# A change to a kernel

A Trainium2 kernel in raw Bass. Each change is traced through the code before it is run; then its result is given, and at the end why.

## The inputs

From the reference program:

~~~python
kernel_name = 'mk_sandwich_d1_jaxref_r8_84cd4a'
~~~

The reference program's inputs, by name, type and shape:

~~~text
L0_attn_x: float32 [8, 512, 128]
L0_attn_norm_g: float32 [128]
L0_attn_norm_b: float32 [128]
L0_attn_Wq: float32 [128, 1024]
L0_attn_Wkv: float32 [128, 2048]
L0_attn_q_scale: float32 [64]
L0_attn_k_scale: float32 [64]
L0_attn_null_kv: float32 [16, 4, 64]
L0_attn_Wout: float32 [1024, 128]
L0_ffn_weight: float32 [128, 128]
L0_ffn_bias: float32 [128]
~~~

## The kernel

This version passes the check below. Parts that the changes do not touch are left out, as marked.

~~~python
from contextlib import ExitStack
import concourse.bass as bass
from concourse import mybir
F32 = mybir.dt.float32
F32R = mybir.dt.float32r
ALU = mybir.AluOpType
ACT = mybir.ActivationFunctionType
AX = mybir.AxisListType
B, N, DIM = 8, 512, 128
H, DH, NNULL = 16, 64, 2
PAIRS = H // 2
TT = N // 128
KT = (N + NNULL + 127) // 128
KCOLS = KT * 128
GROUP = 16
PAD = 2 * KT + (KT - 1) * (128 // GROUP - 1)
MAX_ROW = PAD
SCALE = 8.0
KEYS = N + NNULL
BOUND = 64.0
DIST = 384 + N + NNULL
EPS = 1e-5
Q0 = [max(0, 128 * kt - NNULL) for kt in range(KT)]
QN = [N - q for q in Q0]
PCOL = [sum(QN[:kt]) for kt in range(KT)]
PW = sum(QN)
CHUNKS = [(0,), (1,), (2, 3, 4)]
NC = len(CHUNKS)
CW = [sum(QN[kt] for kt in c) for c in CHUNKS]
STEPS = range(PAIRS)
MIDDLE = {0: [("v0", 2)], 1: [("y", 0)], 2: [("v1", 0)], 3: [("v1", 2)], 4: [("v1", 4)], 5: [("xT", 1)], 6: [("xd", 0)],
          7: [("v0", 0)]}
LATE = {0: [("v0", 3)], 1: [("y", 1)], 2: [("v1", 1)], 3: [("v1", 3)], 4: [("xT", 0)], 6: [("f", 0)], 7: [("v0", 1)]}
END = {0: [("v0", 4)]}
def slot(table, u, first, last):
    uses = table.get(u, [])
    if first:
        uses = [("wd", 0) if k[0] == "xd" else k for k in uses if k[0] not in ("y", "f")]
    if last:
        uses = [k for k in uses if k[0] != "xT" and not (k[0] == "v0" and u == 7)]
    return uses
def group_of(u):
    return ("q", u + 2) if u % 2 == 0 else ("k", u + 3)
def step_of(what, v):
    return v - v % 2 - (2 if what == "q" else 3)
def bank_uses(first, last):
    a, b, c = [], [], []
    for u in STEPS:
# ... lines 49 to 59 left out
USES_PRO = [[("xT", 1), ("tok", 5), ("tok", 6), ("tok", 7)],
            [("null", 0), ("xT", 0)],
            [("kT", PAIRS), ("kT", PAIRS + 1), ("qT", PAIRS), ("v0", 0), ("v0", 1)]]
USES_TAIL = [[("xd", 0)], [("f", 0)], [("sum", PAIRS - 1)]]
TURN = 2
class Body:
    def __init__(self, b, first=False, last=False):
        self.b, self.first, self.last = b, first, last
        self.uses = bank_uses(first, last)
        if first:
            self.start, self.before = [len(u) for u in USES_PRO], USES_PRO
        else:
            self.start = [(b - 1) * len(loop) + (len(pro) + len(one)) for pro, one, loop in
                          zip(USES_PRO, bank_uses(True, False), bank_uses(False, False))]
            self.before = bank_uses(False, False)
        self.shift = PAIRS
    def _at(self, bank, key):
        if key in self.uses[bank]:
            return self.start[bank] + self.uses[bank].index(key)
        before = self.before[bank]
        return self.start[bank] - (len(before) - before.index((key[0], key[1] + self.shift)))
    def w(self, *key):
        bank = next(i for i, uses in enumerate(self.uses) if key in uses)
        return self._at(bank, key), bank
    def tok(self, u):
        return self._at(0, ("tok", u))
    def late(self, u):
        uses = [slot(LATE, s, self.first, self.last) + slot(END, s, self.first, self.last) for s in range(u)]
        return self.start[1] + sum(len(x) for x in uses)
    def n(self, *key):
        return self._at(TURN, key)
    def place(self, table, u):
        return slot(table, u, self.first, self.last)
    def ahead(self, v):
        return v < PAIRS or not self.last
    def behind(self, v):
        return v >= 0 or not self.first
    def pair(self, v):
        return self.b * PAIRS + v
class Prologue(Body):
    def __init__(self):
        self.b, self.first, self.last = -1, False, False
        self.uses, self.start = USES_PRO, [0] * 3
    def late(self, u):
        return len(USES_PRO[1])
class Tail(Body):
    def __init__(self):
        last = Body(B - 1, last=True)
        self.b, self.first, self.last = B - 1, False, True
        self.uses, self.before, self.shift = USES_TAIL, last.uses, 0
        self.start = [s + len(u) for s, u in zip(last.start, last.uses)]
def every_batch(eng, prologue, body, tail):
    prologue(Prologue())
    body(Body(0, first=True))
    with eng.Fori(1, B - 1) as b:
        body(Body(b))
    body(Body(B - 1, last=True))
    tail(Tail())
def wait_apart(eng, sem, value, carrier):
    eng.wait_ge(sem, value)
    if not isinstance(value, int):
        eng.sem_inc(carrier, 1)
DVE_STEPS_PRO, DVE_STEPS_FIRST, DVE_STEPS_LOOP = 20, 30, 58
def layer(nc, ins, out):
    (x, norm_g, norm_b, wq, wkv, q_scale, k_scale, null_kv, wout, weight, bias,
     c_ident, c_ones2, c_bias, c_krows, c_qrows, c_dist, c_slopes) = ins
    maxima = nc.dram_tensor("maxima", (B * PAIRS, 2, N), F32, kind="Internal").ap()
    with ExitStack() as ctx:
        def sb(name, shape, dt=F32):
            return ctx.enter_context(nc.sbuf_tensor(name, shape, dt))
        def split(name, shape):
            return [sb(f"{name}_{part}", shape, F32R) for part in ("hi", "lo")]
        def psum(name, shape):
            return ctx.enter_context(nc.psum_tensor(name, shape, F32))
        def sem(name):
            return ctx.enter_context(nc.semaphore(name))
# ... lines 136 to 139 left out
        w_q, w_k, w_v = (split(n, [128, H * DH]) for n in ("w_q", "w_k", "w_v"))
        wout_sb = sb("wout_sb", [128, PAIRS, DIM])
        wf_sb, wdT = sb("wf_sb", [128, 128]), sb("wdT", [128, 128])
# ... lines 143 to 151 left out
        var, lnv, rstd = sb("var", [128, TT]), sb("lnv", [128, TT]), sb("rstd", [128, TT])
        fstats, fmv = sb("fstats", [128, TT, 6]), sb("fmv", [128, TT, 2])
        fvar, flnv, frstd = sb("fvar", [128, TT]), sb("flnv", [128, TT]), sb("frstd", [128, TT])
        xln, xn = sb("xln", [128, TT, DIM]), sb("xn", [128, TT, DIM])
        xlnT = split("xlnT", [128, KCOLS])
# ... lines 157 to 161 left out
        v_sb = sb("v_sb", [128, KT, H * DH])
# ... lines 163 to 172 left out
        g_x, g_s, g_h, g_y = (sb(n, [128, N]) for n in ("g_x", "g_s", "g_h", "g_y"))
        scale_rows, large = sb("scale_rows", [1, 2 * DH]), sb("large", [1, 1])
        is_large = sb("is_large", [1, 1], mybir.dt.int32)
        def flat(t):
            return t[:].rearrange("p t d -> p (t d)")
        wd_sb, xd, xdT, xnT_f, out_sb = g_y[:, 0:128], g_y[:], flat(u_sb), flat(tmp), g_s
# ... lines 179 to 201 left out
        var_ready, rstd_ready, var_ln = sem("var_ready"), sem("rstd_ready"), sem("var_ln")
        fvar_ready, frstd_ready, fvar_ln = sem("fvar_ready"), sem("frstd_ready"), sem("fvar_ln")
        normed = sem("normed")
        xd_ready, out_ready = sem("xd_ready"), sem("out_ready")
        null_in, null_ln, null_r_ready = sem("null_in"), sem("null_ln"), sem("null_r_ready")
        wd_ready, null_ready = sem("wd_ready"), sem("null_ready")
# ... lines 208 to 222 left out
        S_LOADS = 8
        S_ROUNDS = B * PAIRS
        S_STEPS = 31
        def each_pair(eng, one):
            with eng.Fori(0, B) as b:
                with eng.Fori(0, PAIRS) as u:
                    one(b, u, b * PAIRS + u)
        def if_large(eng, search):
            eng.wait_ge(large_found, 1)
            flag = eng.value_load(is_large[0:1, 0:1])
            with eng.If(flag > 0):
                search()
            return flag
        N_CONST, N_LATE, N_ROWS = 8, 4, 6
        HALF = [slice(0, DH), slice(DH, 128)]
        BIAS = [slice(0, PAD + 1), slice(DH, DH + PAD + 1)]
# ... lines 239 to 243 left out
            def one(t, b):
                return t[bass.ds(b, 1)].rearrange("b p t d -> p (b t) d")
# ... lines 246 to 285 left out
            def store(b):
                sp.dma_start(one(out_t, b), out_sb[:].rearrange("p (t d) -> p t d", d=DIM)).then_inc(out_stored, 16)
            def load_x1(b):
                sp.dma_start(x1[:], one(x_t, b)).then_inc(x1_loaded, 16)
            def prologue(c):
                load_x1(0)
            def body(c):
                if not c.last:
                    sp.wait_ge(normed, c.b * 2 + 1)
                    sp.dma_start(x_in[:], one(x_t, c.b + 1)).then_inc(x_loaded, 16)
                if not c.first:
                    sp.wait_ge(out_ready, c.b)
                    store(c.b - 1)
                    load_x1(c.b)
            def tail(c):
                sp.wait_ge(out_ready, B)
                store(B - 1)
                sp.wait_ge(out_stored, 16 * B)
# ... lines 304 to 337 left out
            def add_first(c, u):
                if c.behind(u - 2):
                    pool.wait_ge(work_filled[TURN], c.n("sum", u - 2) + 1)
                for half in range(2):
                    p, a = probs[u % 2][half], added[u % 2][half]
                    pool.wait_ge(masked_early, c.pair(u) * 2 + half + 1)
                    pool.tensor_tensor(a[:], p[:, Q0[1]:N], p[:, PCOL[1]:PCOL[1] + QN[1]], ALU.add).then_inc(adding, 1)
            def add_rest(c, u):
                for half in range(2):
                    p, a = probs[u % 2][half], added[u % 2][half]
                    pool.wait_ge(masked, c.pair(u) * 2 + half + 1)
                    for kt in range(2, KT):
                        at = Q0[kt] - Q0[1]
                        pool.wait_ge(adding, c.pair(u) * 6 + half * 2 + kt)
                        pool.tensor_tensor(a[:, at:], a[:, at:], p[:, PCOL[kt]:PCOL[kt] + QN[kt]], ALU.add) \
                            .then_inc(adding if kt < KT - 1 else summed, 1)
            def search():
                pool.wait_ge(s_stored, S_ROUNDS * 32)
                pool.wait_ge(rows_in, 16 * N_ROWS)
            large_flag = if_large(pool, search)
            def set_rows(c, v):
                if not isinstance(c, Prologue):
                    wait_apart(pool, scored, (c.pair(v) - 1) * 2 * NC, pool_waited)
                with pool.If(large_flag > 0):
                    for half in range(2):
                        row = DH * half + MAX_ROW
                        pool.dma_start(q_rows[v % 2][row:row + 1, :], maxima[bass.ds(c.pair(v), 1), half]).then_inc(max_in, 16)
                    wait_apart(pool, max_in, c.pair(v) * 32 + 32, pool_waited)
                pool.sem_inc(rows_set, 1)
            def prologue(c):
                set_rows(c, PAIRS)
            def body(c):
                for u in STEPS:
                    if c.behind(u - 1):
                        mask(c, u - 1, 2)
                        add_rest(c, u - 1)
                    mask(c, u, 0)
                    if c.ahead(u + 1):
                        set_rows(c, u + 1)
                    mask(c, u, 1)
                    add_first(c, u)
            def tail(c):
                mask(c, PAIRS - 1, 2)
                add_rest(c, PAIRS - 1)
            every_batch(pool, prologue, body, tail)
        @block.scalar
        def _(act):
# ... lines 385 to 401 left out
            def exps(c, u, j):
                p0, v = PCOL[CHUNKS[j][0]], u % PAIRS
                for half in range(2):
                    k = (u * NC + j) * 2 + half
                    act.wait_ge(scored, c.b * (PAIRS * 2 * NC) + k + 1)
                    if j == 0 and half == 0 and c.behind(u - 2):
                        act.wait_ge(work_filled[TURN], c.n("sum", u - 2) + 1)
                    act.activation(probs[v % 2][half][:, p0:p0 + CW[j]], ps_scores[:, k % 4, 0:CW[j]], ACT.Exp,
                                   bias=key_bias[:, 2 * v + half:2 * v + half + 1]).then_inc(exped, 1)
            def squares(c, u):
                act.wait_ge(work_filled[0], c.tok(u) + 1)
                act.activation(sq[:], ps_work[:, 0:2, :], ACT.Square).then_inc(squared, 1)
            def roots(c, u):
                act.wait_ge(reduced, c.pair(u) + 4)
                act.activation(ln_ss[:], ss[:], ACT.Ln).then_inc(ss_ln, 1)
                act.wait_ge(ss_ln, c.pair(u) + 4)
                act.activation(r_tok[:], ln_ss[:], ACT.Exp, scale=-0.5).then_inc(rooted, 1)
            def root_sum(c, v):
                n = c.n("sum", v)
                act.wait_ge(work_filled[TURN], n + 1)
                act.activation(r_s[:], ps_work[:, TURN, :], ACT.Ln).then_inc(work_evacuated[TURN], 1)
                act.wait_ge(work_evacuated[TURN], n + 1)
                act.activation(r_s[:], r_s[:], ACT.Exp, scale=-1.0).then_inc(root_ready, 1)
            def high_q(c, v):
                act.wait_ge(work_filled[TURN], c.n("qT", v) + 1)
                if not isinstance(c, Prologue):
                    act.wait_ge(scored, (c.pair(v) - 1) * 2 * NC)
                act.activation(q_hi[v % 2][:], ps_work[:, TURN, :], ACT.Copy, scale=qk_scale[:, 0:1]).then_inc(q_high, 1)
            def high_k(c, v):
                act.wait_ge(work_filled[TURN], c.n("kT", v) + 1)
                act.activation(k_hi[:, v % PAIRS, NNULL:NNULL + N], ps_work[:, TURN, :], ACT.Copy).then_inc(k_high, 1)
            def rstd_of(ready, k, v, ln, ln_done, dst, done):
                act.wait_ge(ready, k + 1)
                act.activation(ln[:], v[:], ACT.Ln).then_inc(ln_done, 1)
                act.wait_ge(ln_done, k + 1)
                act.activation(dst[:], ln[:], ACT.Exp, scale=-0.5).then_inc(done, 1)
            def high_x(c, k):
                n, bank = c.w("xT", k)
                act.wait_ge(work_filled[bank], n + 1)
                if k == 0:
                    act.activation(xlnT[0][:, NNULL:NNULL + N], ps_work[:, bank, :], ACT.Copy).then_inc(x_high[0], 1)
                else:
                    act.activation(xnT_f, ps_work[:, bank, :], ACT.Identity, bias=b_sb[:, 0:1], scale=g_sb[:, 0:1]) \
                        .then_inc(work_evacuated[bank], 1)
                    act.wait_ge(work_evacuated[bank], n + 1)
                    act.activation(xnT[0][:], xnT_f, ACT.Copy).then_inc(x_high[1], 1)
            def evacuate_work(c, uses):
                for what, t in uses:
                    if what == "xT":
                        high_x(c, t)
                    if what in ("v0", "v1") and t > 0:
                        n, bank = c.w(what, t)
                        cols = slice(0, 512) if what == "v0" else slice(512, 1024)
                        act.wait_ge(work_filled[bank], n + 1)
                        act.activation(v_sb[:, t, cols], ps_work[:, bank, :], ACT.Copy).then_inc(work_evacuated[bank], 1)
            def split_weights(k, parts):
                act.wait_ge(weights_in[k], 16)
                act.activation(parts[0][:], w_in[:, k, :], ACT.Copy).then_inc(w_high, 1)
# ... lines 460 to 484 left out
                evacuate_work(c, [("v0", 1)])
            def body(c):
                for u in STEPS:
                    if c.behind(u - 1):
                        exps(c, u - 1, 2)
                    if c.ahead(u + 1):
                        high_q(c, u + 1)
                    if c.ahead(group_of(u)[1]):
                        squares(c, u)
                    exps(c, u, 0)
                    if c.ahead(group_of(u)[1]):
                        roots(c, u)
                    if c.ahead(u + 2):
                        high_k(c, u + 2)
                    exps(c, u, 1)
                    if c.behind(u - 1):
                        root_sum(c, u - 1)
                    evacuate_work(c, c.place(MIDDLE, u))
                    if u in (1, 2) and not c.last:
                        rstd_of(var_ready, (c.b + 1) * 2 + u - 1, var, lnv, var_ln, rstd, rstd_ready)
                    if u in (2, 3, 7) and not c.first:
                        rstd_of(fvar_ready, (c.b - 1) * 3 + (2, 3, 7).index(u), fvar, flnv, fvar_ln, frstd, frstd_ready)
                    if u == 4 and not c.last:
                        evacuate_work(c, c.place(LATE, u))
            def tail(c):
                exps(c, PAIRS - 1, 2)
                root_sum(c, PAIRS - 1)
                for k in range(3):
                    rstd_of(fvar_ready, (B - 1) * 3 + k, fvar, flnv, fvar_ln, frstd, frstd_ready)
            every_batch(act, prologue, body, tail)
        @block.tensor
        def _(pe):
            def search():
                def one_pair(b, u, i):
                    pe.wait_ge(s_turn, i + 1)
                    for k, src in enumerate((xln, xn)):
                        for t in range(TT):
                            mm = pe.transpose(ps_work[:, k, 128 * t:128 * t + 128], src[:, t, :], ident[:])
                    mm.then_inc(s_turned, 1)
                    pe.wait_ge(s_features, i + 1)
                    pe.matmul(ps_work[:, 0, :], s_wq, s_xnT, start=True, stop=True)
                    pe.matmul(ps_work[:, 1, :], s_wk, s_xT, start=True, stop=True).then_inc(s_projected, 1)
                    pe.wait_ge(s_squares, i + 1)
                    pe.matmul(ps_work[:, 2, :], ones2[:], s_qr, start=True, stop=True)
                    pe.matmul(ps_heads[:], ones2[:], s_kr[:, NNULL:NNULL + N], start=True, stop=True)
                    pe.matmul(ps_work[:, 0, 0:NNULL], ones2[:], s_kr[:, 0:NNULL], start=True, stop=True).then_inc(s_summed, 1)
                    pe.wait_ge(s_operands, i + 1)
                    for half in range(2):
                        for t in range(TT):
# ... lines 534 to 539 left out
                            pe.matmul(ps_scores[:, at + 1, 0:NNULL], q, s_k[HALF[half], N:N + NNULL],
                                      start=True, stop=True).then_inc(s_scored, 1)
                pe.wait_ge(consts_in, 16 * N_CONST)
                each_pair(pe, one_pair)
            if_large(pe, search)
            def use_work(c, *key):
                n, bank = c.w(*key)
                if not (isinstance(n, int) and n < 1):
                    pe.wait_ge(work_evacuated[bank], n)
                return ps_work[:, bank, :]
            def filled(c, *key):
                return work_filled[c.w(*key)[1]]
            def product(out_, a, b_):
                pe.matmul(out_, a[0], b_[0], start=True, stop=False)
                pe.matmul(out_, a[0], b_[1], start=False, stop=False)
                return pe.matmul(out_, a[1], b_[0], start=False, stop=True)
            def project(c, u):
# ... lines 557 to 559 left out
                if isinstance(c, Prologue) and u < 7:
                    pe.wait_ge(w_low, 1 if what == "k" else 2)
                use_work(c, "tok", u)
                pe.wait_ge(work_evacuated[1], c.late(u))
                for t in range(TT):
                    at = lead + 128 * t
                    o = ps_work[:, t // 2, 256 * (t % 2):256 * (t % 2) + 256]
                    mm = product(o, [x_[:, at:at + 128] for x_ in src], [w[:, cols] for w in weights])
                mm.then_inc(work_filled[0], 1)
            def turn(c, what, v):
                src, col = (qn if what == "qT" else kn), 128 * (v % 2)
                pe.wait_ge(work_evacuated[0], c.tok(step_of(what[0], v)) + 1)
                transposes(use_work(c, what, v), lambda t: src[:, t, col:col + 128], work_filled[TURN])
            def scores(c, u, j):
# ... lines 574 to 580 left out
                for kt in CHUNKS[j]:
# ... lines 582 to 586 left out
                    for n, (kk, qq, rows) in enumerate(parts):
                        for half in range(2):
                            o = ps_scores[0:end - 128 * kt, (k + half) % 4, at:at + QN[kt]]
                            mm = pe.matmul(o, kk[rows[half], :], qq[u % 2][rows[half], Q0[kt]:],
                                           start=(n == 0), stop=(n == len(parts) - 1))
                            if kt == CHUNKS[j][-1] and n == len(parts) - 1:
                                mm.then_inc(scored, 1)
                    at += QN[kt]
            def weigh(c, u):
                k = c.pair(u)
                pe.wait_ge(masked, 2 * k + 2)
                if c.behind(u - 1):
                    pe.wait_ge(headed, k)
                for kt in range(KT):
                    for half in range(2):
                        h0 = DH * (2 * (u % PAIRS) + half)
                        mm = pe.matmul(ps_heads[HALF[half], Q0[kt]:], v_sb[:, kt, h0:h0 + DH],
                                       probs[u % 2][half][:, PCOL[kt]:PCOL[kt] + QN[kt]],
                                       start=(kt == 0), stop=(kt == KT - 1))
                mm.then_inc(weighted, 1)
            def sums(c, u):
                o = use_work(c, "sum", u)
                pe.wait_ge(summed, c.pair(u) * 2 + 2)
                for half in range(2):
                    pe.matmul(o[HALF[half], 0:Q0[1]], ones[:], probs[u % 2][half][:, 0:Q0[1]], start=True, stop=True)
                for half in range(2):
                    mm = pe.matmul(o[HALF[half], Q0[1]:], ones[:], added[u % 2][half][:], start=True, stop=True)
                mm.then_inc(work_filled[TURN], 1)
            def value_tile(c, half, t):
                o = use_work(c, f"v{half}", t)
                product(o, [p[:, 128 * t:128 * t + 128] for p in xlnT],
                        [w[:, 512 * half:512 * half + 512] for w in w_v]).then_inc(filled(c, f"v{half}", t), 1)
            def transposes(o, src, done):
                for t in range(TT):
                    mm = pe.transpose(o[:, 128 * t:128 * t + 128], src(t), ident[:])
                mm.then_inc(done, 1)
            def turn_x(c, b, k):
                src = (xln, xn)[k]
                pe.wait_ge(normed, b * 2 + k + 1)
                transposes(use_work(c, "xT", k), lambda t: src[:, t, :], filled(c, "xT", k))
            def x_turned(c):
                pe.wait_ge(xn_split, c.b + 2)
            def add_out(o, t, pairs):
                for v in pairs:
                    mm = pe.matmul(o, heads[:, v, 128 * t:128 * t + 128], wout_sb[:, v, :],
                                   start=(v == 0), stop=(v == PAIRS - 1))
                return mm
            def project_out(c, k):
                pe.wait_ge(headed, c.pair(0))
                o = use_work(c, "y", k)
                for i in range(2):
                    mm = add_out(o[:, 128 * i:128 * i + 128], 2 * k + i, range(PAIRS))
                mm.then_inc(filled(c, "y", k), 1)
            def turn_xd(c, b):
                pe.wait_ge(xd_ready, b + 1)
                transposes(use_work(c, "xd", 0), lambda t: xd[:, 128 * t:128 * t + 128], filled(c, "xd", 0))
            def linear(c):
                o = use_work(c, "f", 0)
                pe.wait_ge(work_evacuated[0], c.w("xd", 0)[0] + 1)
                for t in range(TT):
                    mm = pe.matmul(o[:, 128 * t:128 * t + 128], xdT[:, 128 * t:128 * t + 128], wdT[:],
                                   start=True, stop=True)
                mm.then_inc(filled(c, "f", 0), 1)
            def prologue(c):
                pe.wait_ge(consts_in, 16 * N_CONST)
                o = use_work(c, "null", 0)
                pe.wait_ge(null_ready, 1)
                pe.matmul(o[:, 0:PAIRS * NNULL], ones2[:], null_sq[:].rearrange("p u n -> p (u n)"),
                          start=True, stop=True).then_inc(work_filled[1], 1)
                turn_x(c, 0, 0)
                turn_x(c, 0, 1)
# ... lines 658 to 664 left out
                pe.wait_ge(w_low, 3)
                value_tile(c, 0, 0)
                value_tile(c, 0, 1)
                pe.wait_ge(rows_in, 16 * N_ROWS)
                pe.wait_ge(wout_in, 16)
                pe.wait_ge(late_in, 16 * N_LATE)
            def fill(c, uses):
                for what, t in uses:
                    if what == "v0":
                        value_tile(c, 0, t)
                    if what == "v1":
                        value_tile(c, 1, t)
                    if what == "y":
                        project_out(c, t)
                    if what == "xd":
                        turn_xd(c, c.b - 1)
                    if what == "wd":
                        pe.wait_ge(wd_ready, 1)
                        pe.transpose(use_work(c, "wd", 0)[:, 0:128], wd_sb, ident[:]).then_inc(work_filled[0], 1)
                    if what == "f":
                        linear(c)
                    if what == "xT":
                        turn_x(c, c.b + 1, t)
            def body(c):
                for u in STEPS:
# ... lines 690 to 708 left out
            def tail(c):
                pe.wait_ge(exped, B * PAIRS * 2 * NC)
                pe.wait_ge(headed, c.pair(PAIRS - 2))
                for t in range(TT):
                    add_out(ps_scores[:, t, 0:DIM], t, range(PAIRS - 2))
                weigh(c, PAIRS - 1)
                sums(c, PAIRS - 1)
                pe.wait_ge(headed, c.pair(PAIRS - 1))
                for t in range(TT):
                    add_out(ps_scores[:, t, 0:DIM], t, [PAIRS - 2])
                pe.wait_ge(headed, c.pair(PAIRS))
                for t in range(TT):
                    mm = add_out(ps_scores[:, t, 0:DIM], t, [PAIRS - 1])
                mm.then_inc(y_summed, 1)
                turn_xd(c, B - 1)
                linear(c)
            every_batch(pe, prologue, body, tail)
        @block.vector
        def _(dve):
            own = Steps(dve, step, dve_waited)
            stepped, settle = own.stepped, own.settle
            def fetch(c, *key):
                n, bank = c.w(*key)
                dve.wait_ge(work_filled[bank], n + 1)
                return ps_work[:, bank, :]
            dve.wait_ge(scales_in, 32)
            dve.tensor_tensor(scale_rows[:, 0:DH], scale_rows[:, 0:DH], scale_rows[:, DH:2 * DH], ALU.mult).then_inc(found, 1)
            dve.wait_ge(found, 1)
            dve.tensor_reduce(large[:], scale_rows[:, 0:DH], AX.X, ALU.max, apply_absolute_value=True).then_inc(found, 1)
            dve.wait_ge(found, 2)
            dve.tensor_scalar(is_large[:], large[:], BOUND / SCALE, None, ALU.is_gt).then_inc(large_found, 1)
            def search():
                sown = Steps(dve, s_step, dve_waited)
                def sdo(ins_):
                    sown.stepped(ins_)
                    sown.settle(apart=True)
                def one_pair(b, u, i):
# ... lines 746 to 772 left out
                    sdo(dve.tensor_scalar(s_q, s_q, qk_scale[:, 0:1], None, ALU.mult))
                    dve.scalar_tensor_tensor(s_k, s_kr, 1e12, s_k, ALU.min, ALU.mult).then_inc(s_operands, 1)
                    dve.wait_ge(s_dist_in, 16)
                    for half in range(2):
# ... lines 777 to 795 left out
            if_large(dve, search)
            def evacuated(c, *key):
                return work_evacuated[c.w(*key)[1]]
            def layer_stats(src, st, agg, v, ready):
                for t in range(TT):
                    stepped(dve.bn_stats(st[:, t, :], src(t)))
                settle(apart=True)
                for t in range(TT):
                    stepped(dve.bn_aggr(agg[:, t, :], st[:, t, :]))
                settle()
                dve.tensor_scalar(v[:], agg[:, :, 1], EPS, None, ALU.add).then_inc(ready, 1)
            def standardise(dst, src, agg, r):
                for t in range(TT):
                    last = dve.tensor_scalar(dst[:, t, :], src[:, t, :], agg[:, t, 0:1], r[:, t:t + 1],
                                             ALU.subtract, ALU.mult)
                return last
            def prep_stats(b):
                dve.wait_ge(x_loaded, b * 16 + 16)
                layer_stats(lambda t: x_in[:, t, :], stats, mv, var, var_ready)
            def prep_xln(b):
                dve.wait_ge(rstd_ready, b * 2 + 1)
                standardise(xln, x_in, mv, rstd).then_inc(normed, 1)
                dve.wait_ge(normed, b * 2 + 1)
                layer_stats(lambda t: xln[:, t, :], stats, mv, var, var_ready)
            def prep_xn(b):
                dve.wait_ge(rstd_ready, b * 2 + 2)
                standardise(xn, xln, mv, rstd).then_inc(normed, 1)
            def evacuate_x(c, k):
                mid = slice(NNULL, NNULL + N)
                if k == 0:
                    src = fetch(c, "xT", 0)
                    dve.wait_ge(x_high[0], c.b + 2)
                    dve.tensor_tensor(xlnT[1][:, mid], src, xlnT[0][:, mid], ALU.subtract).then_inc(evacuated(c, "xT", k), 1)
                else:
                    dve.wait_ge(x_high[1], c.b + 2)
                    dve.tensor_tensor(xnT[1][:], xnT_f, xnT[0][:], ALU.subtract).then_inc(xn_split, 1)
            def evacuate_v(c, half, t):
                cols = slice(512 * half, 512 * half + 512)
                src = fetch(c, f"v{half}", t)
                if t == 0:
                    ins_ = dve.tensor_tensor(v_sb[:, 0, cols], src, null_v[:, cols], ALU.add)
                else:
                    ins_ = dve.tensor_copy(v_sb[:, t, cols], src)
                ins_.then_inc(evacuated(c, f"v{half}", t), 1)
            def reduce_squares(c, u):
                dve.wait_ge(squared, c.pair(u) + 4)
                dve.tensor_reduce(ss[:], sq[:].rearrange("p w (g d) -> p (w g) d", d=DH), AX.X, ALU.add).then_inc(reduced, 1)
            def normalise(c, u):
                what, v = group_of(u)
                fetch(c, "tok", u)
                dve.wait_ge(rooted, c.pair(u) + 4)
                if u == 7 or not isinstance(c, Prologue):
                    dve.wait_ge(work_filled[TURN], c.n(what + "T", v - 1) + 1)
                dst = qn if what == "q" else kn
                dve.scalar_tensor_tensor(dst[:].rearrange("p t (g d) -> p (t g) d", d=DH),
                                         r_tok[:].rearrange("p (g d) -> p g d", d=1).to_broadcast([128, 4 * TT, DH]), 1e12,
                                         ps_work[:, 0:2, :].rearrange("p w (g d) -> p (w g) d", d=DH), ALU.min, ALU.mult) \
                    .then_inc(work_evacuated[0], 1)
            def split_k(c, v):
                u = v % PAIRS
                mid = slice(NNULL, NNULL + N)
                src = fetch(c, "kT", v)
                dve.wait_ge(k_high, c.pair(v) + 1)
                dve.tensor_tensor(k_lo[:, u, mid], src, k_hi[:, u, mid], ALU.subtract).then_inc(work_evacuated[TURN], 1)
            def split_q(c, v):
                s = v % 2
                src = fetch(c, "qT", v)
                dve.wait_ge(q_high, c.pair(v) + 1)
                dve.scalar_tensor_tensor(q_lo[s][:], src, qk_scale[:, 0:1], q_hi[s][:],
                                         ALU.mult, ALU.subtract).then_inc(work_evacuated[TURN], 1)
            def finish_heads(c, u):
                dve.wait_ge(root_ready, c.pair(u) + 1)
                dve.wait_ge(weighted, c.pair(u) + 1)
                dve.tensor_tensor(heads[:, u % PAIRS, :], ps_heads[:, :], r_s[:], ALU.mult).then_inc(headed, 1)
            def quantise_scale(src, width):
                nb = width // 32
                stepped(dve.tensor_reduce(amax[:, 0:nb], blocks(src), AX.X, ALU.max, apply_absolute_value=True))
                settle()
                stepped(dve.tensor_scalar(scl[:, 0:nb], amax[:, 0:nb], 1 / 7.5, 1e-30, ALU.mult, ALU.max))
                settle()
                stepped(dve.reciprocal(rscl[:, 0:nb], scl[:, 0:nb]))
                settle()
                stepped(dve.tensor_tensor(blocks(g_x[:, 0:width]), blocks(src), spread(rscl[:, 0:nb], nb), ALU.mult))
                settle()
            def quantise_step(width):
                gx, gs, gh, gy = (g[:, 0:width] for g in (g_x, g_s, g_h, g_y))
                stepped(dve.tensor_tensor(gs, gx, gx, ALU.mult))
                settle()
                stepped(dve.tensor_scalar(gh, gs, 4.0, 1 / 16, ALU.is_ge, ALU.mult))
                stepped(dve.tensor_scalar(gy, gs, 16.0, 2 / 16, ALU.is_ge, ALU.mult))
                settle()
                stepped(dve.scalar_tensor_tensor(gh, gh, 1 / 16, gy, ALU.add, ALU.add))
                settle()
            def quantise_round(width):
                gx, gs, gh, gy = (g[:, 0:width] for g in (g_x, g_s, g_h, g_y))
                stepped(dve.scalar_tensor_tensor(gs, gh, 1.5 * 2 ** 24, gx, ALU.mult, ALU.add))
                settle()
                stepped(dve.scalar_tensor_tensor(gy, gh, -1.5 * 2 ** 24, gs, ALU.mult, ALU.add))
                settle()
                stepped(dve.tensor_tensor(gs, gy, gx, ALU.subtract))
                settle()
            def quantise_ties(width, done):
                nb = width // 32
                gx, gs, gh, gy = (g[:, 0:width] for g in (g_x, g_s, g_h, g_y))
                stepped(dve.tensor_tensor(gs, gs, gh, ALU.is_equal))
                settle()
                stepped(dve.tensor_tensor(gs, gs, gh, ALU.mult))
                settle()
                stepped(dve.scalar_tensor_tensor(gy, gs, -2.0, gy, ALU.mult, ALU.add))
                settle()
                dve.tensor_tensor(blocks(gy), blocks(gy), spread(scl[:, 0:nb], nb), ALU.mult).then_inc(done, 1)
            def blocks(a):
                return a.rearrange("p (a e) -> p a e", e=32)
            def spread(a, nb):
                return a.rearrange("p (a e) -> p a e", e=1).to_broadcast([128, nb, 32])
            def finish_y(c, k):
                src = fetch(c, "y", k)
                dve.tensor_copy(flat(y_sb)[:, 256 * k:256 * k + 256], src[:, 0:256]).then_inc(evacuated(c, "y", k), 1)
                if k == 1:
                    for i in range(2):
                        n, bank = c.w("y", i)
                        dve.wait_ge(work_evacuated[bank], n + 1)
                    layer_stats(lambda t: y_sb[:, t, :], fstats, fmv, fvar, fvar_ready)
            def finish_x1(b, y=y_sb):
                dve.wait_ge(frstd_ready, b * 3 + 1)
                stepped(standardise(tmp, y, fmv, frstd))
                dve.wait_ge(x1_loaded, b * 16 + 16)
                settle()
                stepped(dve.tensor_tensor(x1[:], tmp[:], x1[:], ALU.add))
                settle()
                layer_stats(lambda t: x1[:, t, :], fstats, fmv, fvar, fvar_ready)
            def start_xd(b):
                dve.wait_ge(frstd_ready, b * 3 + 2)
                stepped(standardise(u_sb, x1, fmv, frstd))
                settle()
                if not (isinstance(b, int) and b == 0):
                    dve.wait_ge(out_stored, 16 * b)
                quantise_scale(flat(u_sb), N)
            def finish_f(c):
                n, bank = c.w("f", 0)
                dve.tensor_tensor(y_sb[:], fetch(c, "f", 0).rearrange("p (t d) -> p t d", d=DIM),
                                  bias_sb[:].rearrange("p (a d) -> p a d", a=1).to_broadcast([128, TT, DIM]),
                                  ALU.add).then_inc(work_evacuated[bank], 1)
                dve.wait_ge(work_evacuated[bank], n + 1)
                layer_stats(lambda t: y_sb[:, t, :], fstats, fmv, fvar, fvar_ready)
            def finish_out(b):
                dve.wait_ge(frstd_ready, b * 3 + 3)
                stepped(standardise(tmp, y_sb, fmv, frstd))
                settle()
                dve.tensor_tensor(out_sb[:], flat(tmp), flat(x1), ALU.add).then_inc(out_ready, 1)
            def evacuate(c, uses, shared=False):
                for what, t in uses:
                    if what in ("v0", "v1") and (t == 0 or not shared):
                        evacuate_v(c, int(what[1]), t)
                    if what == "y":
                        finish_y(c, t)
                    if what == "xd":
                        dve.tensor_copy(xdT, fetch(c, "xd", 0)).then_inc(evacuated(c, "xd", 0), 1)
                    if what == "wd":
                        dve.tensor_copy(wdT[:], fetch(c, "wd", 0)[:, 0:128]).then_inc(evacuated(c, "wd", 0), 1)
                    if what == "f":
                        finish_f(c)
                    if what == "xT":
                        evacuate_x(c, t)
            def low_weights(k, parts):
                dve.wait_ge(w_high, k + 1)
                dve.tensor_tensor(parts[1][:], w_in[:, k, :], parts[0][:], ALU.subtract).then_inc(w_low, 1)
# ... lines 963 to 1000 left out
            def body(c):
                own.start(DVE_STEPS_PRO if c.first else (c.b - 1) * DVE_STEPS_LOOP + (DVE_STEPS_PRO + DVE_STEPS_FIRST))
                for u in STEPS:
                    if c.behind(u - 2):
                        finish_heads(c, u - 2)
                    if c.ahead(u + 1):
                        split_q(c, u + 1)
                    if c.ahead(group_of(u)[1]):
                        reduce_squares(c, u)
                        normalise(c, u)
                    if c.ahead(u + 2):
                        split_k(c, u + 2)
                    if not c.last:
                        if u == 1:
                            prep_stats(c.b + 1)
                        if u == 2:
                            prep_xln(c.b + 1)
                    if c.first:
                        if u == 4:
                            quantise_scale(wf_sb[:], 128)
                        if u == 5:
                            quantise_round(128)
                    if not c.first:
                        if u == 3:
                            finish_x1(c.b - 1)
                        if u == 4:
                            start_xd(c.b - 1)
                        if u == 5:
                            quantise_round(N)
                    evacuate(c, c.place(MIDDLE, u), True)
                    evacuate(c, c.place(LATE, u))
                    if not c.last and u == 2:
                        prep_xn(c.b + 1)
                    if u == 4:
                        quantise_step(128 if c.first else N)
                    if u == 5 and c.first:
                        quantise_ties(128, wd_ready)
                    elif u == 5:
                        quantise_ties(N, xd_ready)
                    evacuate(c, c.place(END, u))
                if not c.first:
                    finish_out(c.b - 1)
                if c.first:
                    own.check(DVE_STEPS_FIRST)
                elif not c.last:
                    own.check(DVE_STEPS_LOOP)
            def tail(c):
                finish_heads(c, PAIRS - 2)
                finish_heads(c, PAIRS - 1)
                dve.wait_ge(y_summed, 1)
                y = ps_scores[:, :, 0:DIM]
                layer_stats(lambda t: y[:, t, :], fstats, fmv, fvar, fvar_ready)
                finish_x1(B - 1, y)
                start_xd(B - 1)
                quantise_step(N)
                quantise_round(N)
                quantise_ties(N, xd_ready)
                evacuate(c, [("xd", 0)])
                finish_f(c)
                finish_out(B - 1)
            every_batch(dve, prologue, body, tail)
    return nc
class Steps:
    def __init__(self, eng, sem, carrier):
        self.carrier = carrier
        self.eng, self.sem, self.base, self.k = eng, sem, 0, 0
    def start(self, base):
        self.base, self.k = base, 0
    def stepped(self, ins):
        self.k += 1
        ins.then_inc(self.sem, 1)
    def settle(self, apart=False):
        if apart:
            wait_apart(self.eng, self.sem, self.base + self.k, self.carrier)
        else:
            self.eng.wait_ge(self.sem, self.base + self.k)
    def check(self, said):
        assert self.k == said, f"{self.k} steps, not {said}"
_INS = ["L0_attn_x", "L0_attn_norm_g", "L0_attn_norm_b", "L0_attn_Wq", "L0_attn_Wkv", "L0_attn_q_scale",
# ... lines 1080 to 1088 left out
    keys = np.arange(N + NNULL)
# ... lines 1090 to 1093 left out
    for kt in range(KT):
# ... lines 1095 to 1098 left out
    for kt in range(KT - 1):
# ... lines 1100 to 1114 left out
def kernel(**inputs):
# ... lines 1116 to 1122 left out
    for name, a in named:
        arrays[f"in_{name}_dram"] = a
        args.append(nc.dram_tensor(f"in_{name}_dram", a.shape, _mybir.dt.from_np(a.dtype), kind="ExternalInput").ap())
    out = nc.dram_tensor("out_dram", (B, N, DIM), F32, kind="ExternalOutput").ap()
# ... lines 1127 to 1130 left out
~~~

## The check

Each version is built for the chip and then run in the instruction-level simulator with its race detector on. The run must end, and the outputs must be finite and agree with the reference within bounds. A version can fail by a data race, a semaphore race, a deadlock, NaN or inf, wrong values, a read of memory that it has not written, or a refusal by the build. The simulator fills memory that was never written with NaN and refuses most reads of bytes that still belong to an earlier tile.

## Change 1, to the kernel above

~~~diff
--- before.py
+++ after.py
@@ -28,10 +28,10 @@
 NC = len(CHUNKS)
 CW = [sum(QN[kt] for kt in c) for c in CHUNKS]
 STEPS = range(PAIRS)
-MIDDLE = {0: [("v0", 2)], 1: [("y", 0)], 2: [("v1", 0)], 3: [("v1", 2)], 4: [("v1", 4)], 5: [("xT", 1)], 6: [("xd", 0)],
+MIDDLE = {0: [("v0", 2)], 1: [("y", 0)], 2: [("v1", 0)], 3: [("v1", 2)], 4: [("xT", 0)], 6: [("xd", 0)],
           7: [("v0", 0)]}
-LATE = {0: [("v0", 3)], 1: [("y", 1)], 2: [("v1", 1)], 3: [("v1", 3)], 4: [("xT", 0)], 6: [("f", 0)], 7: [("v0", 1)]}
-END = {0: [("v0", 4)]}
+LATE = {0: [("v0", 3)], 1: [("y", 1)], 2: [("v1", 1)], 3: [("v1", 3)], 4: [("xT", 1)], 6: [("f", 0)], 7: [("v0", 1)]}
+END = {0: [("v0", 4)], 3: [("v1", 4)]}
 def slot(table, u, first, last):
     uses = table.get(u, [])
     if first:
@@ -494,18 +494,17 @@
                     exps(c, u, 0)
                     if c.ahead(group_of(u)[1]):
                         roots(c, u)
+                    if u in (2, 3, 7) and not c.first:
+                        rstd_of(fvar_ready, (c.b - 1) * 3 + (2, 3, 7).index(u), fvar, flnv, fvar_ln, frstd, frstd_ready)
                     if c.ahead(u + 2):
                         high_k(c, u + 2)
                     exps(c, u, 1)
                     if c.behind(u - 1):
                         root_sum(c, u - 1)
                     evacuate_work(c, c.place(MIDDLE, u))
-                    if u in (1, 2) and not c.last:
-                        rstd_of(var_ready, (c.b + 1) * 2 + u - 1, var, lnv, var_ln, rstd, rstd_ready)
-                    if u in (2, 3, 7) and not c.first:
-                        rstd_of(fvar_ready, (c.b - 1) * 3 + (2, 3, 7).index(u), fvar, flnv, fvar_ln, frstd, frstd_ready)
-                    if u == 4 and not c.last:
-                        evacuate_work(c, c.place(LATE, u))
+                    evacuate_work(c, c.place(LATE, u))
+                    if u in (0, 1) and not c.last:
+                        rstd_of(var_ready, (c.b + 1) * 2 + u, var, lnv, var_ln, rstd, rstd_ready)
             def tail(c):
                 exps(c, PAIRS - 1, 2)
                 root_sum(c, PAIRS - 1)
@@ -894,13 +893,15 @@
                 settle()
                 stepped(dve.tensor_tensor(gs, gy, gx, ALU.subtract))
                 settle()
-            def quantise_ties(width, done):
-                nb = width // 32
+            def quantise_ties(width):
                 gx, gs, gh, gy = (g[:, 0:width] for g in (g_x, g_s, g_h, g_y))
                 stepped(dve.tensor_tensor(gs, gs, gh, ALU.is_equal))
                 settle()
                 stepped(dve.tensor_tensor(gs, gs, gh, ALU.mult))
                 settle()
+            def quantise_end(width, done):
+                nb = width // 32
+                gs, gy = g_s[:, 0:width], g_y[:, 0:width]
                 stepped(dve.scalar_tensor_tensor(gy, gs, -2.0, gy, ALU.mult, ALU.add))
                 settle()
                 dve.tensor_tensor(blocks(gy), blocks(gy), spread(scl[:, 0:nb], nb), ALU.mult).then_inc(done, 1)
@@ -1011,33 +1012,30 @@
                     if c.ahead(u + 2):
                         split_k(c, u + 2)
                     if not c.last:
+                        if u == 0:
+                            prep_stats(c.b + 1)
                         if u == 1:
-                            prep_stats(c.b + 1)
+                            prep_xln(c.b + 1)
+                    if not c.first:
                         if u == 2:
-                            prep_xln(c.b + 1)
-                    if c.first:
-                        if u == 4:
-                            quantise_scale(wf_sb[:], 128)
-                        if u == 5:
-                            quantise_round(128)
-                    if not c.first:
+                            finish_x1(c.b - 1)
                         if u == 3:
-                            finish_x1(c.b - 1)
-                        if u == 4:
                             start_xd(c.b - 1)
-                        if u == 5:
-                            quantise_round(N)
+                    elif u == 3:
+                        quantise_scale(wf_sb[:], 128)
+                    width = 128 if c.first else N
+                    if u == 4:
+                        quantise_step(width)
+                    if u == 5:
+                        quantise_round(width)
+                        quantise_ties(width)
+                    if u == 6:
+                        quantise_end(width, wd_ready if c.first else xd_ready)
                     evacuate(c, c.place(MIDDLE, u), True)
-                    evacuate(c, c.place(LATE, u))
-                    if not c.last and u == 2:
+                    evacuate(c, c.place(LATE, u), True)
+                    evacuate(c, c.place(END, u))
+                    if not c.last and u == 1:
                         prep_xn(c.b + 1)
-                    if u == 4:
-                        quantise_step(128 if c.first else N)
-                    if u == 5 and c.first:
-                        quantise_ties(128, wd_ready)
-                    elif u == 5:
-                        quantise_ties(N, xd_ready)
-                    evacuate(c, c.place(END, u))
                 if not c.first:
                     finish_out(c.b - 1)
                 if c.first:
@@ -1054,7 +1052,8 @@
                 start_xd(B - 1)
                 quantise_step(N)
                 quantise_round(N)
-                quantise_ties(N, xd_ready)
+                quantise_ties(N)
+                quantise_end(N, xd_ready)
                 evacuate(c, [("xd", 0)])
                 finish_f(c)
                 finish_out(B - 1)
~~~

### Trace

**Step 1. Hunks in order.**
1. Tables: `("v1", 4)` moves from MIDDLE 4 to END 3. `("xT", 0)` moves from LATE 4 to MIDDLE 4, and `("xT", 1)` from MIDDLE 5 to LATE 4. This touches the `ps_work` banks and `work_filled`/`work_evacuated` counts.
2. Scalar body: the `fvar` roots move before `high_k`. LATE is now evacuated by Scalar at every step. The `var` roots move to u = 0, 1.
3. `quantise_ties` is split and `quantise_end` is new; `quantise_end` touches g_s, g_y and scl.
4. Vector body: `prep_stats`, `prep_xln`, `prep_xn`, `finish_x1` and `start_xd` come earlier. LATE is evacuated with `shared=True`.
5. Tail: both quantise halves are called.

**Step 2. Is each tile evacuated exactly once?** LATE holds v0/3, v1/1, v1/3 and v0/1, all with t > 0. Scalar takes them by `t > 0`, and Vector skips them by `(t == 0 or not shared)`. END 0 and END 3 call `evacuate(c, c.place(END, u))` unshared on Vector, and Scalar never visits END. y and f stay on Vector. xT/1 gets its increment from Scalar in `high_x`, and its `xn_split` from Vector. In the last body `slot` drops xT and the u = 7 v0 tiles for both engines. Each use has one evacuation.

**Step 3. Do the counts follow the tables?** `start`, `_at` and `late` derive from `bank_uses` and the tables. `late(u)` counts LATE and END, based on `start[1]`, so bank 1 carries those two. The body of `bank_uses` is left out; that it lists END generically cannot be seen, though `late` does. At u = 3, bank 1 takes v1/3 and then v1/4, so `late(4)` grows by one. Prologue banks are looked up by key, so xT/1 in bank 0 there does no harm.

**Step 4. Does project(5) still see the new xlnT?** `group_of(5)` gives k 8, the next batch. Previously xT/0 sat in LATE 4 and `pe.wait_ge(work_evacuated[1], c.late(u))` covered it. Now it is a MIDDLE use in bank 0, directly before tok 5, so `use_work(c, "tok", u)` waits for it. Its increment is on the subtraction that writes `xlnT[1]`, and this follows `x_high[0]`. Both halves are written by then.

**Step 5. Is xlnT overwritten too soon?** Its current-batch readers are the value tiles, the last being v1/4 at END 3, and project(3). Scalar writes only after `work_filled` of xT/0, a later TensorE instruction. Matmuls complete in program order (the Trainium skill, TensorE page), so those reads are over.

**Step 6. Is xnT overwritten while project(4) reads it?** Project(4) makes q 6 of this batch. The new writer waits for xT/1, filled at LATE 4. Project(4) waits on `late(4)`, which excludes LATE 4 and so puts it ahead of that fill. The q projection of the next batch is u = 6, and `x_turned` waits on `xn_split`; its call is in left-out lines, but the increment now merely comes earlier.

**Step 7. tmp is `xnT_f`.** Can Scalar's write at u = 4 meet Vector's `finish_x1`, now at u = 2? Vector's read of tmp is settled before the statistics of x1 raise `fvar_ready` to (b-1)·3+2. Scalar at u = 3 runs `rstd_of(..., index 1)` and waits for that value. For c.b = 1 this is 2, for c.b = 4 it is 11, for the last body there is no xT. `finish_out` reuses tmp only after Vector itself passed `x_high[1]`. The order holds both ways.

**Step 8. Are v tiles ready for weigh?** `weigh` waits only on `masked` and `headed`. Pair 4 first needs the v1 columns. v1/4 is now copied by Vector, no longer covered by Scalar's program order through `exped`. Project(4) waits `late(4)`, which includes END 3, before step 5's work can exist; it also runs in the last body, since 7 < PAIRS. For pair 0, v0/3 and v0/4 are covered by `late(1)`. The exact place of `weigh` is left out; the masks of pair 4 need `exps(4, 2)`, issued by Scalar in step 5.

**Step 9. Waits around the moved roots.** For c.b = 1, step 0: Vector's `prep_stats(2)` raises `var_ready` to 5, and Scalar waits k+1 = 5 with k = 4 at the end of step 0. Vector's `prep_xln(2)` in step 1 waits `rstd_ready` 5. Its statistics give 6; Scalar waits 6 at the end of step 1, and `prep_xn` wants 6 last in Vector's step 1. Scalar's step 1 needs `reduced` and split_k's evacuation, both earlier on Vector. First body: k = 2, 3, also consistent.
The fvar wait at u = 2 needs y/1 from Vector's step 1; at u = 3 it needs `finish_x1` in Vector's step 2; at u = 7 it needs f in Vector's step 6. None needs the later `high_k` or `exps(u, 1)` of the same Scalar step. `late(7)` also puts f's fill before tok 7, which `squares` has already awaited.

**Step 10. Could END's fill lock up?** v0/4 in bank 1 now waits for Scalar to evacuate v0/3, after `exps(0, 1)` and `root_sum(-1)`. If TensorE filled END before issuing the sum or scores those need, the chain would close. Lines 690 to 708 are left out. The printed order on Vector puts END last. The point stays open, with no printed line against it.

**Step 11. Input DMA.** SP loads x_in for c.b+1 after `normed` c.b*2+1, reached in the previous body, so step 0 finds its input coming. x1 for `finish_x1` is loaded after `out_ready`, at the end of the previous Vector body. No cycle arises.

**Step 12. Quantiser.** The sequence is scale at 3, step at 4, round and ties at 5, each settled, and end at 6, whose last multiply raises `done`. `quantise_end` precedes `evacuate(MIDDLE, 6)`, which needs `xd_ready` or `wd_ready`. g_s is out_sb; the `out_stored` wait is still in `start_xd`. scl is not rewritten between 3 and 6. xdT is u_sb: the write at u = 3 follows the last f fetch. The step totals are unchanged, since no `stepped` call was added or lost, so 30 and 58 hold.

**Step 13. Tok in bank 1.** The `use_work` of LATE fills waits only on bank 1, while tok's release is on bank 0. Wherever LATE is non-empty and tok runs, MIDDLE is also non-empty (u = 0 to 4 and 6, 7) and its `use_work` waits for tok's release, so long as MIDDLE precedes LATE as on the other engines.

**Step 14. Weighing.** No fault was found in the printed lines. The riskiest new access is Vector's write of v1/4 before `weigh`, closed by `pe.wait_ge(work_evacuated[1], c.late(u))`. The remaining doubt is a deadlock through TensorE's unseen fill order. The forecast is a pass.

Verdict before the run: it passes the check (chance of passing: 80 in 100).

### Result

The version passed the check. It also gave the right result on a Trainium2 chip.

## Why change 1 passed

A near version read memory that it had not written, or went out of bounds:

~~~text
RuntimeError: Attempt to read data for sbuf tensor v_sb (id: 56) accessed memory that's partially uninitialized
~~~

From that version to this one:

~~~diff
--- before.py
+++ after.py
@@ -32,5 +32,5 @@
           7: [("v0", 0)]}
 LATE = {0: [("v0", 3)], 1: [("y", 1)], 2: [("v1", 1)], 3: [("v1", 3)], 4: [("xT", 1)], 6: [("f", 0)], 7: [("v0", 1)]}
-END = {0: [("v4", 0)]}
+END = {0: [("v0", 4)], 3: [("v1", 4)]}
 def slot(table, u, first, last):
     uses = table.get(u, [])
@@ -600,5 +600,4 @@
                     for half in range(2):
                         h0 = DH * (2 * (u % PAIRS) + half)
-                        keys = min(128, KEYS - 128 * kt)
                         mm = pe.matmul(ps_heads[HALF[half], Q0[kt]:], v_sb[:, kt, h0:h0 + DH],
                                        probs[u % 2][half][:, PCOL[kt]:PCOL[kt] + QN[kt]],
@@ -617,11 +616,4 @@
                 product(o, [p[:, 128 * t:128 * t + 128] for p in xlnT],
                         [w[:, 512 * half:512 * half + 512] for w in w_v]).then_inc(filled(c, f"v{half}", t), 1)
-            def value_end(c):
-                o = use_work(c, "v4", 0)
-                for n, (x_, w) in enumerate(((xlnT[0], w_v[0]), (xlnT[0], w_v[1]), (xlnT[1], w_v[0]))):
-                    for half in range(2):
-                        mm = pe.matmul(o[HALF[half], :], x_[:, N:N + DH].bitcast(F32),
-                                       w[:, 512 * half:512 * half + 512].bitcast(F32), start=(n == 0), stop=(n == 2))
-                mm.then_inc(filled(c, "v4", 0), 1)
             def transposes(o, src, done):
                 for t in range(TT):
@@ -682,6 +674,4 @@
                     if what == "v1":
                         value_tile(c, 1, t)
-                    if what == "v4":
-                        value_end(c)
                     if what == "y":
                         project_out(c, t)
@@ -847,10 +837,4 @@
                     ins_ = dve.tensor_copy(v_sb[:, t, cols], src)
                 ins_.then_inc(evacuated(c, f"v{half}", t), 1)
-            def evacuate_end(c):
-                src = fetch(c, "v4", 0)
-                for half in range(2):
-                    ins_ = dve.tensor_copy(v_sb[0:KEYS - N, KT - 1, 512 * half:512 * half + 512],
-                                           src[DH * half:DH * half + KEYS - N, :])
-                ins_.then_inc(evacuated(c, "v4", 0), 1)
             def reduce_squares(c, u):
                 dve.wait_ge(squared, c.pair(u) + 4)
@@ -965,6 +949,4 @@
                     if what in ("v0", "v1") and (t == 0 or not shared):
                         evacuate_v(c, int(what[1]), t)
-                    if what == "v4":
-                        evacuate_end(c)
                     if what == "y":
                         finish_y(c, t)
~~~

The easiest place to break is the last value tile. `weigh` reads `v_sb[:, kt, h0:h0 + DH]` on all 128 partitions for every `kt`, including tile 4. This change moves `("v1", 4)` to END 3, so Vector alone copies it. `dve.tensor_copy(v_sb[:, t, cols], src)` writes every partition, and `END = {0: [("v0", 4)], 3: [("v1", 4)]}` covers columns 0–511 and 512–1023. For order, `pe.wait_ge(work_evacuated[1], c.late(u))` counts END 3 from `late(4)` on. That TensorE issues project(4) before pair 4's `weigh` is likely, since those lines are left out.

The near version filled tile 4 through `("v4", 0)`. Its `evacuate_end` wrote only `v_sb[0:KEYS - N, KT - 1, ...]`, which is 2 partitions. It computed `keys`, but the matmul still read `v_sb[:, kt, ...]`. Partitions 2 to 127 of tile 4 had no printed writer, which fits "partially uninitialized" for `v_sb`. The message names no instruction, so `weigh` as the reader is likely, though it is the only printed reader of `v_sb`. The rule, that the matmuls of `weigh` must not read unwritten bytes, comes from the check and the message.

The trace in hindsight. Step 8 decided it by tracing v1/4 to `weigh` through `late(4)`, but it checked order only, never which partitions the copy covers; step 2 counted evacuations only. Step 8 is false in "since 7 < PAIRS": `group_of(4)` gives q 6, so the test is 6 < 8, with the same outcome. Step 9's "which squares has already awaited" does not hold for the last body, where `group_of(7)[1]` is 10 and `squares` is skipped. Step 11's load of x1 after `out_ready` does not hold for c.b = 1, whose x1 comes from `load_x1(0)` in SP's prologue with no such wait; no cycle arises there either. Steps 3, 4, 6, 8, 10 and 13 rest partly on left-out lines; in step 6, waiting on `late(4)` does not by itself put project(4) before the fill. The pass settles step 10's deadlock doubt for this program.

To carry over. When the evacuation of a partly filled last tile is moved or reshaped, compare the partitions the copy writes with the partitions the consuming matmul reads, as well as the wait between them.
